# A change to a kernel

A Trainium2 kernel in raw Bass. Each change is traced through the code before it is run; then its result is given, and at the end why.

## The kernel

This version passes the check below.

~~~python
from contextlib import ExitStack
import concourse.bass as bass
from concourse import mybir
F32 = mybir.dt.float32
F32R = mybir.dt.float32r
ALU = mybir.AluOpType
ACT = mybir.ActivationFunctionType
AX_X = mybir.AxisListType.X
P = 128
GROUP = 8
WARM = (9, 3, 5, 9, 4, 4, 0)
def adaln_ffn(nc, x, cond, W0, b0, W1, b1, W2, b2, weight, bias_k, W_base, b_base, A_w, B_w,
              router_w, cores, out):
    BATCH, CH, D = x.shape
    KC = W2.shape[1]
    O = W_base.shape[0]
    E, R, _ = cores.shape
    SPT = P // CH
    TILES = BATCH * CH // P
    GROUPS = TILES // GROUP
    DC = D // P
    OH = O // 2
    SM = R + E
    COLS = (OH + SM, OH)
    SCALING = 2.0
    AC = 8
    STACK = 3 * KC
    assert E * R == P and O % 2 == 0 and D % P == 0 and TILES % GROUP == 0 and BATCH == P
    HIGH, MIDDLE, LOW, BIAS = 0, 32, 64, 96
    YBUFS = 4
    NBIAS = 5
    x_t = x.rearrange("(g j s) c d -> g j (s c) d", j=GROUP, s=SPT)
    out_t = out.rearrange("(g j s) c d -> g j (s c) d", j=GROUP, s=SPT)
    with ExitStack() as ctx:
        def sb(name, shape, dt=F32):
            return ctx.enter_context(nc.sbuf_tensor(name, shape, dt))
        def ps(name, shape):
            return ctx.enter_context(nc.psum_tensor(name, shape, F32))
        def sem(name):
            return ctx.enter_context(nc.semaphore(name))
        ident = sb("ident", [P, P])
        ones_r = sb("ones_r", [P, P], F32R)
        gelu_one = sb("gelu_one", [P, 1])
        cond_sb = sb("cond_sb", [P, P])
        condT = sb("condT", [P, P])
        W0_sb = sb("W0_sb", [P, P])
        W1_sb = sb("W1_sb", [P, P])
        W2_sb = sb("W2_sb", [P, KC])
        b0_col = sb("b0_col", [P, 1])
        b1_col = sb("b1_col", [P, 1])
        b2_bc = sb("b2_bc", [P, KC])
        h1T = sb("h1T", [P, P])
        h2T = sb("h2T", [P, P])
        clog = sb("clog", [P, KC])
        cnmax = sb("cnmax", [P, 1])
        cexp = sb("cexp", [P, KC])
        csum = sb("csum", [P, 1])
        crinv = sb("crinv", [P, 1])
        att = sb("att", [P, KC])
        att_h = sb("att_h", [P, KC], F32R)
        att3 = sb("att3", [P, 3, KC])
        attS = sb("attS", [STACK, P], F32R)
        kw = sb("kw", [KC, CH + 1, CH])
        kw_h = sb("kw_h", [KC, CH + 1, CH], F32R)
        kw_l = sb("kw_l", [KC, CH + 1, CH], F32R)
        kwS = sb("kwS", [STACK, CH + 1, CH], F32R)
        ablk = sb("ablk", [P, TILES, SPT, CH])
        aggb_hl = sb("aggb_hl", [P, 2, CH], F32R)
        aggb_col = sb("aggb_col", [P, TILES])
        bias_rows = sb("bias_rows", [P, TILES * P])
        Wb_sb = sb("Wb_sb", [P, O // P, D])
        ar_sb = sb("ar_sb", [SM, D])
        Bw_sb = sb("Bw_sb", [P, O // P, R])
        bb_row = sb("bb_row", [1, O])
        cores_sb = sb("cores_sb", [P, R])
        WT_h = sb("WT_h", [P, DC, 2, COLS[0]], F32R)
        WT_l = sb("WT_l", [P, DC, 2, COLS[0]], F32R)
        wsum_s = sb("wsum_s", [P, SM])
        wsum_parts = sb("wsum_parts", [P, O // P, DC])
        scrap = sb("scrap", [P, O // P, P])
        wsum_col = sb("wsum_col", [P, O // P])
        wsum_a = sb("wsum_a", [SM, 1])
        wsum_hl = sb("wsum_hl", [O // P, 2, P], F32R)
        bb_hl = sb("bb_hl", [1, 2, O], F32R)
        core_h = sb("core_h", [P, BIAS], F32R)
        core_l = sb("core_l", [P, BIAS], F32R)
        tail_w = sb("tail_w", [P, O], F32R)
        x_sb = sb("x_sb", [P, GROUP, D])
        yT_h = sb("yT_h", [P, YBUFS, DC, P], F32R)
        yT_l = sb("yT_l", [P, YBUFS, DC, P], F32R)
        small = sb("small", [P, SM])
        nmax = sb("nmax", [P, 1])
        eprob = sb("eprob", [P, E])
        esum = sb("esum", [P, 1])
        rinv = sb("rinv", [P, 1])
        z = sb("z", [P, E, R])
        zT_h = sb("zT_h", [P, P], F32R)
        zT_l = sb("zT_l", [P, P], F32R)
        tail_s = sb("tail_s", [P, 2, P], F32R)
        out_sb = sb("out_sb", [P, GROUP, O])
        pm = [ps("pm0", [P, 2, 512]), ps("pm1", [P, 2, 512])]
        pq = ps("pq", [P, 2, 512])
        px = ps("px", [P, 512])
        pz = ps("pz", [P, 512])
        pzT = pz[:, 0:P]
        pmT = pz[0:BIAS, P:2 * P]
        agg_banks = [pq[:], pm[1][:], pm[0][:], pq[:]]
        w_banks = [pm[0][:, 0], pm[0][:, 1], pm[1][:, 0], pm[1][:, 1]]
        arT = px[:, 0:DC * SM]
        bwT = pm[1][0:R, 1]
        wsumT = pm[1][0:O // P, 0, 0:P]
        wsum_bc = pz[:, P:P + SM]
        def pm_of(g, j):
            return pq if last_tile(g, j) else pm[j % 2]
        def yT_bank(g, j):
            return pq[:, 1] if is_tile(g, j, 1) else px[:]
        ld_cond, ld_w0, ld_w1, ld_w2 = sem("ld_cond"), sem("ld_w0"), sem("ld_w1"), sem("ld_w2")
        ld_b0, ld_b1, ld_b2, ld_kw = sem("ld_b0"), sem("ld_b1"), sem("ld_b2"), sem("ld_kw")
        ld_ar, ld_bw, ld_bb = sem("ld_ar"), sem("ld_bw"), sem("ld_bb")
        ld_wb = [sem(f"ld_wb{k}") for k in range(DC)]
        ld_cores = sem("ld_cores")
        ld_x = [sem(f"ld_x{j}") for j in range(GROUP)]
        stored = [sem(f"stored{j}") for j in range(GROUP)]
        rows_back = sem("rows_back")
        tail_rows = sem("tail_rows")
        ones_set, zeros_set, ablk_zero_d, ablk_zero_p = (
            sem("ones_set"), sem("zeros_set"), sem("ablk_zero_d"), sem("ablk_zero_p"))
        ident_ok, tail_s_set = sem("ident_ok"), sem("tail_s_set")
        condT_ps, condT_ok = sem("condT_ps"), sem("condT_ok")
        h1_ps, h1_ok, h2_ps, h2_ok = sem("h1_ps"), sem("h1_ok"), sem("h2_ps"), sem("h2_ok")
        clog_ps, clog_ok, cnmax_ok, cexp_ok = sem("clog_ps"), sem("clog_ok"), sem("cnmax_ok"), sem("cexp_ok")
        crinv_ok, att_ok, att3_ok, attT_ps, attS_ok = (
            sem("crinv_ok"), sem("att_ok"), sem("att3_ok"), sem("attT_ps"), sem("attS_ok"))
        kw_h_ok, kw_l_ok, kwS_back = sem("kw_h_ok"), sem("kw_l_ok"), sem("kwS_back")
        aggw_ps, ablk_a, ablk_d = sem("aggw_ps"), sem("ablk_a"), sem("ablk_d")
        aggb_ps, aggb_hl_ok, aggb_col_ok = sem("aggb_ps"), sem("aggb_hl_ok"), sem("aggb_col_ok")
        arT_ps, arT_h_ok, arT_l_ok = sem("arT_ps"), sem("arT_h_ok"), sem("arT_l_ok")
        wT_ps, wT_h_ok, wT_l_ok = sem("wT_ps"), sem("wT_h_ok"), sem("wT_l_ok")
        wsum_parts_ok, wsum_last_ok, wsum_a_ok, wsum_col_ok, wsum_ps = (
            sem("wsum_parts_ok"), sem("wsum_last_ok"), sem("wsum_a_ok"), sem("wsum_col_ok"), sem("wsum_ps"))
        wsum_h_ok, wsum_l_ok, wsum_s_ok = sem("wsum_h_ok"), sem("wsum_l_ok"), sem("wsum_s_ok")
        bb_h_ok, bb_l_ok = sem("bb_h_ok"), sem("bb_l_ok")
        bwT_ps, bwT_h_ok, bwT_l_ok = sem("bwT_ps"), sem("bwT_h_ok"), sem("bwT_l_ok")
        core_h_ok, core_l_ok = sem("core_h_ok"), sem("core_l_ok")
        yT_ps, yT_h_ok, yT_l_ok = sem("yT_ps"), sem("yT_h_ok"), sem("yT_l_ok")
        u_ps = sem("u_ps")
        small_ok, nmax_ok, eprob_ok, rinv_ok, z_ok = (
            sem("small_ok"), sem("nmax_ok"), sem("eprob_ok"), sem("rinv_ok"), sem("z_ok"))
        zT_ps, zT_h_ok, zT_l_ok = sem("zT_ps"), sem("zT_h_ok"), sem("zT_l_ok")
        mT_ps, mT_h_ok, mT_l_ok = sem("mT_ps"), sem("mT_h_ok"), sem("mT_l_ok")
        brow_ok = sem("brow_ok")
        tail_ps = [sem("tail_ps0"), sem("tail_ps1")]
        final_ok = [sem("final_ok0"), sem("final_ok1")]
        block = ctx.enter_context(nc.Block())
        def tile_of(g, j):
            return g * GROUP + j
        def nth_of_parity(g, j):
            return g * (GROUP // 2) + j // 2
        def wait_past(eng, semaphore, n):
            if not (isinstance(n, int) and n <= 0):
                eng.wait_ge(semaphore, n)
        def back(g, j, n):
            return (g, j - n) if j >= n else (g - 1, j - n + GROUP)
        def ahead(g, j, n):
            return (g, j + n) if j + n < GROUP else (g + 1, j + n - GROUP)
        def real(g, j):
            return not isinstance(g, int) or 0 <= tile_of(g, j) < TILES
        def is_tile(g, j, t):
            return isinstance(g, int) and tile_of(g, j) == t
        def first(g, j):
            return is_tile(g, j, 0)
        def last_tile(g, j):
            return is_tile(g, j, TILES - 1)
        def run(eng, step, closing=None):
            for j in range(GROUP):
                step(0, j)
            with eng.Fori(1, GROUPS - 1) as g:
                for j in range(GROUP):
                    step(g, j)
            for j in range(GROUP - 2 if closing else GROUP):
                step(GROUPS - 1, j)
            if closing:
                closing()
            else:
                step(GROUPS, 0)
        @block.sync
        def _(sp):
            def load_wb(k):
                sp.dma_start(Wb_sb[:, :, k * P:(k + 1) * P],
                             W_base[:, k * P:(k + 1) * P].rearrange("(c p) d -> p c d", p=P)).then_inc(ld_wb[k], 16)
            def stack_kw(n, part):
                sp.dma_start(kwS[n * KC:(n + 1) * KC].bitcast(F32), part[:].bitcast(F32)).then_inc(kwS_back, 16)
            def load_x(g, j):
                sp.dma_start(x_sb[:, j, :], x_t[g, j]).then_inc(ld_x[j], 16)
            sp.dma_start(cond_sb[:], cond).then_inc(ld_cond, 16)
            sp.dma_start(W0_sb[:], W0).then_inc(ld_w0, 16)
            sp.dma_start(kw[:, 0:CH, :], weight.rearrange("k o i one -> k o (i one)")).then_inc(ld_kw, 16)
            sp.dma_start(kw[:, CH, :], bias_k).then_inc(ld_kw, 16)
            sp.dma_start(W1_sb[:], W1).then_inc(ld_w1, 16)
            load_wb(0)
            sp.dma_start(ar_sb[0:R, :], A_w).then_inc(ld_ar, 16)
            sp.dma_start(ar_sb[R:SM, :], router_w).then_inc(ld_ar, 16)
            load_wb(1)
            sp.wait_ge(kw_h_ok, 1)
            stack_kw(0, kw_h)
            stack_kw(1, kw_h)
            sp.wait_ge(kw_l_ok, 1)
            stack_kw(2, kw_l)
            load_wb(2)
            load_wb(3)
            load_x(0, 0)
            load_x(0, 1)
            load_x(0, 2)
            load_x(0, 3)
            sp.wait_ge(zeros_set, 1)
            sp.wait_ge(bb_l_ok, 1)
            sp.dma_start(tail_w[BIAS + 3:BIAS + NBIAS, :].bitcast(F32),
                         bb_hl[:].rearrange("p r o -> p (r o)").bitcast(F32)).then_inc(tail_rows, 16)
            sp.wait_ge(aggb_hl_ok, 2)
            for r, part in enumerate((0, 1, 0)):
                sp.dma_start(bias_rows[BIAS + r:BIAS + r + 1, :],
                             aggb_hl[:, part, :].bitcast(F32)).then_inc(rows_back, 16)
            load_x(0, 4)
            sp.wait_ge(wsum_h_ok, 1)
            sp.wait_ge(wsum_l_ok, 1)
            for r, part in enumerate((0, 0, 1)):
                sp.dma_start(tail_w[BIAS + r:BIAS + r + 1, :].bitcast(F32),
                             wsum_hl[:, part, :].bitcast(F32)).then_inc(tail_rows, 16)
            for j in range(5, GROUP):
                load_x(0, j)
            def store(g, j):
                n = nth_of_parity(g, j)
                if last_tile(g, j):
                    for h in range(2):
                        cols = slice(h * OH, (h + 1) * OH)
                        sp.wait_ge(final_ok[j % 2], n + h + 1)
                        sp.dma_start(out_t[g, j][:, cols], out_sb[:, j, cols]).then_inc(stored[j], 16)
                else:
                    sp.wait_ge(final_ok[j % 2], n + 1)
                    sp.dma_start(out_t[g, j], out_sb[:, j, :]).then_inc(stored[j], 16)
            def step(g, j):
                if real(g, j):
                    store(g, j)
                    if real(g + 1, j):
                        sp.wait_ge(yT_ps, tile_of(g, j) + 1)
                        load_x(g + 1, j)
            run(sp, step)
            for j in range(GROUP):
                sp.wait_ge(stored[j], 16 * (GROUPS + (1 if j == GROUP - 1 else 0)))
        @block.gpsimd
        def _(pool):
            pool.memset(ident[:], 0.0).then_inc(ident_ok, 1)
            pool.wait_ge(ident_ok, 1)
            pool.affine_select(out=ident[:], in_=ident[:], compare_op=ALU.not_equal, fill=1.0, base=0,
                               pattern=[[-1, P]], channel_multiplier=1).then_inc(ident_ok, 1)
            pool.dma_start(b0_col[:], b0.unsqueeze(1)).then_inc(ld_b0, 16)
            pool.dma_start(b1_col[:], b1.unsqueeze(1)).then_inc(ld_b1, 16)
            pool.dma_start(W2_sb[:], W2).then_inc(ld_w2, 16)
            pool.dma_start(b2_bc[:], b2.unsqueeze(0).to_broadcast([P, KC])).then_inc(ld_b2, 16)
            pool.dma_start(Bw_sb[:], B_w.rearrange("(c p) r -> p c r", p=P)).then_inc(ld_bw, 16)
            pool.dma_start(bb_row[:], b_base.unsqueeze(0)).then_inc(ld_bb, 16)
            pool.dma_start(cores_sb[:], cores.rearrange("e r q -> (e r) q")).then_inc(ld_cores, 16)
            pool.wait_ge(ident_ok, 2)
            pool.memset(ablk[:, TILES // 2:TILES], 0.0).then_inc(ablk_zero_p, 1)
            pool.wait_ge(ablk_zero_p, 1)
            pool.memset(core_h[:].bitcast(F32), 0.0)
            pool.memset(core_l[:].bitcast(F32), 0.0)
            pool.memset(tail_w[:].bitcast(F32), 0.0).then_inc(zeros_set, 1)
            pool.wait_ge(zeros_set, 1)
            pool.memset(tail_s[BIAS:P].bitcast(F32), 1.0).then_inc(tail_s_set, 1)
            pool.wait_ge(tail_s_set, 1)
            pool.wait_ge(ld_bb, 16)
            pool.tensor_copy(bb_hl[0:1, 0, :], bb_row[:]).then_inc(bb_h_ok, 1)
            pool.wait_ge(bb_h_ok, 1)
            pool.tensor_tensor(bb_hl[0:1, 1, :], bb_row[:], bb_hl[0:1, 0, :].bitcast(F32),
                               ALU.subtract).then_inc(bb_l_ok, 1)
            pool.wait_ge(bb_l_ok, 1)
            pool.wait_ge(rows_back, 16 * 3)
            def bias_rows_of(g, j):
                m = tile_of(g, j)
                par = j % 2
                wait_past(pool, brow_ok, m)
                wait_past(pool, tail_ps[par], 2 * nth_of_parity(g, j))
                pool.tensor_copy(tail_s[BIAS:BIAS + 3, par, :],
                                 bias_rows[BIAS:BIAS + 3, bass.ds(m * P, P)]).then_inc(brow_ok, 1)
            for j in range(GROUP):
                bias_rows_of(0, j)
            with pool.Fori(1, GROUPS) as g:
                for j in range(GROUP):
                    bias_rows_of(g, j)
        @block.tensor
        def _(pe):
            def mix(g, j):
                t = tile_of(g, j)
                pe.wait_ge(ld_x[j], 16 * (g + 1))
                if not is_tile(g, j, 1):
                    wait_past(pe, yT_l_ok, t)
                moving = ablk[:, bass.ds(t, 1), :, :].rearrange("p t s o -> p (t s o)")
                for k in range(DC):
                    last = pe.matmul(yT_bank(g, j)[:, k * P:(k + 1) * P], x_sb[:, j, k * P:(k + 1) * P], moving,
                                     start=True, stop=True)
                last.then_inc(yT_ps, 1)
            def product(g, j, half, k0=0, k1=DC):
                par = j % 2
                if half == 0 and not last_tile(g, j):
                    wait_past(pe, final_ok[par], nth_of_parity(g, j))
                for k in range(k0, k1):
                    if first(g, j) and half == 0:
                        pe.wait_ge(wT_l_ok, k + 1)
                    for n, (s, w) in enumerate(((yT_h, WT_h), (yT_h, WT_l), (yT_l, WT_h))):
                        last = pe.matmul(pm_of(g, j)[:, half, 0:COLS[half]], s[:, j % YBUFS, k, :],
                                         w[:, k, half, 0:COLS[half]],
                                         start=(k == 0 and n == 0), stop=(k == DC - 1 and n == 2))
                if half == 0:
                    last.then_inc(u_ps, 1)
            def z_transpose(g, j):
                m = tile_of(g, j)
                pe.wait_ge(z_ok, m + 1)
                pe.transpose(pzT, z[:].rearrange("p e r -> p (e r)"), ident[:]).then_inc(zT_ps, 1)
            def core_product(g, j):
                pe.wait_ge(zT_l_ok, tile_of(g, j) + 1)
                for n, (s, w) in enumerate(((core_h, zT_h), (core_h, zT_l), (core_l, zT_h))):
                    last = pe.matmul(pmT, s[:], w[:], start=(n == 0), stop=(n == 2))
                last.then_inc(mT_ps, 1)
            def tail(g, j):
                m = tile_of(g, j)
                par = j % 2
                pe.wait_ge(mT_l_ok, m + 1)
                for half in range(2):
                    pe.matmul(pm_of(g, j)[:, half, 0:OH], tail_s[:, par, :],
                              tail_w[:, half * OH:(half + 1) * OH],
                              start=False, stop=True, skip_group_check=True).then_inc(tail_ps[par], 1)
            def keep_busy(n, bank=pq[:, 0]):
                for _ in range(n):
                    pe.transpose(bank[:, 0:P], ident[:], ident[:])
            def transposes_w(k):
                pe.wait_ge(ld_wb[k], 16)
                for c in range(O // P):
                    last = pe.transpose(w_banks[k][:, c * P:(c + 1) * P],
                                        Wb_sb[:, c, k * P:(k + 1) * P], ident[:])
                last.then_inc(wT_ps, 1)
            pe.wait_ge(ident_ok, 2)
            keep_busy(WARM[0])
            pe.wait_ge(ld_cond, 16)
            pe.transpose(pz[:, 0:P], cond_sb[:], ident[:]).then_inc(condT_ps, 1)
            keep_busy(WARM[1])
            pe.wait_ge(ld_w0, 16)
            pe.wait_ge(condT_ok, 1)
            pe.matmul(pz[:, P:2 * P], W0_sb[:], condT[:], start=True, stop=True).then_inc(h1_ps, 1)
            keep_busy(WARM[2])
            pe.wait_ge(ld_w1, 16)
            pe.wait_ge(h1_ok, 1)
            pe.matmul(pz[:, 0:P], W1_sb[:], h1T[:], start=True, stop=True).then_inc(h2_ps, 1)
            pe.wait_ge(ld_w2, 16)
            pe.wait_ge(h2_ok, 1)
            pe.matmul(pz[:, P:P + KC], h2T[:], W2_sb[:], start=True, stop=True).then_inc(clog_ps, 1)
            transposes_w(0)
            pe.wait_ge(ld_ar, 32)
            for k in range(DC):
                last = pe.transpose(arT[:, k * SM:(k + 1) * SM], ar_sb[:, k * P:(k + 1) * P], ident[0:SM, 0:SM])
            last.then_inc(arT_ps, 1)
            keep_busy(WARM[3])
            pe.wait_ge(att3_ok, 2)
            pe.transpose(pz[0:STACK, 0:P], att3[:].rearrange("p n k -> p (n k)"), ident[:]).then_inc(attT_ps, 1)
            transposes_w(1)
            pe.wait_ge(kwS_back, 16 * 3)
            pe.wait_ge(attS_ok, 1)
            for n, banks in enumerate(agg_banks):
                if n == 2:
                    pe.wait_ge(arT_l_ok, 1)
                    keep_busy(WARM[4], px)
                    pe.wait_ge(wT_l_ok, 2)
                if n == 3:
                    pe.matmul(pz[:, 2 * P:2 * P + CH], attS[:], kwS[:, CH, :], start=True, stop=True)
                    pe.matmul(pz[0:CH, 3 * P:4 * P], kwS[:, CH, :], attS[:], start=True, stop=True)
                    pe.wait_ge(wsum_a_ok, 1)
                    pe.matmul(wsum_bc, wsum_a[:].to_broadcast([SM, P]), ident[0:SM, 0:SM],
                              start=True, stop=True).then_inc(aggb_ps, 1)
                    keep_busy(WARM[5], px)
                    pe.wait_ge(ablk_a, 1)
                for c in range(AC):
                    last = pe.matmul(banks[0:CH, c // 4, (c % 4) * P:(c % 4 + 1) * P], kwS[:, n * AC + c, :], attS[:],
                                     start=True, stop=True)
                last.then_inc(aggw_ps, 1)
            pe.wait_ge(ablk_d, 1)
            transposes_w(2)
            transposes_w(3)
            keep_busy(WARM[6], px)
            pe.wait_ge(ablk_a, 3)
            pe.wait_ge(ablk_d, 2)
            mix(0, 0)
            mix(0, 1)
            def transposes_bw():
                pe.wait_ge(ld_bw, 16)
                for c in range(O // P):
                    last = pe.transpose(bwT[:, c * P:(c + 1) * P], Bw_sb[:, c, :], ident[:])
                last.then_inc(bwT_ps, 1)
            def column_sums():
                pe.wait_ge(wsum_col_ok, 1)
                pe.transpose(wsumT, wsum_col[:], ident[:]).then_inc(wsum_ps, 1)
            def step(g, j):
                r = back(g, j, 1)
                if first(*r):
                    pe.wait_ge(wsum_l_ok, 1)
                    pe.wait_ge(yT_l_ok, 2)
                if first(g, j):
                    pe.wait_ge(yT_l_ok, 1)
                product(g, j, 0)
                if first(g, j):
                    transposes_bw()
                if first(*r):
                    pe.wait_ge(core_l_ok, 1)
                if real(*r):
                    core_product(*r)
                if real(*ahead(g, j, 2)):
                    mix(*ahead(g, j, 2))
                if first(g, j):
                    column_sums()
                if first(*r):
                    pe.wait_ge(tail_rows, 64)
                if first(*r):
                    pe.wait_ge(bwT_l_ok, 1)
                product(g, j, 1, 0, 1)
                if real(*r):
                    tail(*r)
                product(g, j, 1, 1, DC)
                if first(g, j):
                    pe.wait_ge(aggb_col_ok, SPT)
                z_transpose(g, j)
            def closing():
                y, a, b = ((GROUPS - 1, GROUP - n) for n in (3, 2, 1))
                product(*a, 0)
                core_product(*y)
                product(*b, 0)
                tail(*y)
                z_transpose(*a)
                product(*a, 1)
                core_product(*a)
                product(*b, 1)
                tail(*a)
                z_transpose(*b)
                core_product(*b)
                tail(*b)
            run(pe, step, closing)
        @block.scalar
        def _(act):
            def high_yT(g, j):
                act.wait_ge(yT_ps, tile_of(g, j) + 1)
                act.activation(yT_h[:, j % YBUFS].rearrange("p c t -> p (c t)"), yT_bank(g, j), ACT.Copy).then_inc(yT_h_ok, 1)
            def exps(g, j):
                act.wait_ge(nmax_ok, tile_of(g, j) + 1)
                act.activation(eprob[:], small[:, R:SM], ACT.Exp, bias=nmax[:, 0:1],
                               accum_out=esum[:, 0:1]).then_inc(eprob_ok, 1)
            def high_zT(g, j):
                act.wait_ge(zT_ps, tile_of(g, j) + 1)
                act.activation(zT_h[:], pzT, ACT.Copy).then_inc(zT_h_ok, 1)
            def high_mT(g, j):
                act.wait_ge(mT_ps, tile_of(g, j) + 1)
                wait_past(act, tail_ps[j % 2], 2 * nth_of_parity(g, j))
                act.activation(tail_s[0:BIAS, j % 2, :], pmT, ACT.Copy).then_inc(mT_h_ok, 1)
            def high_w(k):
                act.wait_ge(wT_ps, k + 1)
                act.activation(WT_h[:, k, :, 0:OH], w_banks[k].rearrange("p (h o) -> p h o", h=2),
                               ACT.Copy).then_inc(wT_h_ok, 1)
            def block_diagonal(n, b0=0, b1=2):
                act.wait_ge(aggw_ps, n + 1)
                c0, c1 = n * AC + b0 * AC // 2, n * AC + b1 * AC // 2
                from_ps = agg_banks[n][0:CH, b0:b1].rearrange("p b (c t s) -> p t (b c) s", c=AC // 2, s=SPT)
                for s in range(SPT):
                    last = act.activation(ablk[s * CH:(s + 1) * CH, :, s, c0:c1], from_ps[:, :, :, s],
                                          ACT.Copy)
                last.then_inc(ablk_a, 1)
            act.wait_ge(ones_set, 1)
            act.activation(gelu_one[:], ones_r[:, 0:1].bitcast(F32), ACT.Gelu)
            act.wait_ge(ld_b0, 16)
            act.wait_ge(h1_ps, 1)
            act.activation(h1T[:], pz[:, P:2 * P], ACT.Gelu, bias=b0_col[:, 0:1]).then_inc(h1_ok, 1)
            act.wait_ge(ld_b1, 16)
            act.wait_ge(h2_ps, 1)
            act.activation(h2T[:], pz[:, 0:P], ACT.Gelu, bias=b1_col[:, 0:1]).then_inc(h2_ok, 1)
            act.wait_ge(cnmax_ok, 1)
            act.activation(cexp[:], clog[:], ACT.Exp, bias=cnmax[:, 0:1], accum_out=csum[:, 0:1]).then_inc(cexp_ok, 1)
            high_w(0)
            act.wait_ge(arT_ps, 1)
            act.activation(WT_h[:, :, 0, OH:OH + SM], arT.rearrange("p (c s) -> p c s", c=DC),
                           ACT.Copy).then_inc(arT_h_ok, 1)
            act.wait_ge(attT_ps, 1)
            act.activation(attS[:], pz[0:STACK, 0:P], ACT.Copy).then_inc(attS_ok, 1)
            high_w(1)
            act.wait_ge(ablk_zero_d, 1)
            act.wait_ge(ablk_zero_p, 1)
            block_diagonal(0)
            block_diagonal(2)
            block_diagonal(3, 0, 1)
            high_w(2)
            high_w(3)
            high_yT(0, 0)
            high_yT(0, 1)
            act.wait_ge(ld_wb[DC - 1], 16)
            for c in range(O // P):
                act.activation(scrap[:, c, :], Wb_sb[:, c, (DC - 1) * P:DC * P], ACT.Copy,
                               accum_out=wsum_parts[:, c, DC - 1:DC]).then_inc(wsum_last_ok, 1)
            def low_rank_weights():
                act.wait_ge(bwT_ps, 1)
                act.wait_ge(zeros_set, 1)
                for row in (HIGH, MIDDLE):
                    act.activation(tail_w[row:row + R, :], bwT, ACT.Copy,
                                   scale=SCALING).then_inc(bwT_h_ok, 1)
                act.wait_ge(ld_cores, 16)
                act.activation(core_h[:].rearrange("p (n c) -> p n c", n=3)[:, :, 0:R],
                               cores_sb[:].unsqueeze(1).to_broadcast([P, 3, R]), ACT.Copy).then_inc(core_h_ok, 1)
            def step(g, j):
                r = back(g, j, 1)
                if real(*r):
                    high_zT(*r)
                if last_tile(g, j):
                    exps(g, j)
                if real(*r):
                    high_mT(*r)
                if real(g, j) and not last_tile(g, j):
                    exps(g, j)
                if first(g, j):
                    act.wait_ge(wsum_ps, 1)
                    act.activation(wsum_hl[:, 0, :], wsumT, ACT.Copy).then_inc(wsum_h_ok, 1)
                if real(*ahead(g, j, 2)):
                    high_yT(*ahead(g, j, 2))
                if first(g, j):
                    low_rank_weights()
            run(act, step)
        @block.vector
        def _(dve):
            def low(out_, whole, high):
                return dve.tensor_tensor(out_, whole, high.bitcast(F32), ALU.subtract)
            def low_yT(g, j):
                dve.wait_ge(yT_h_ok, tile_of(g, j) + 1)
                low(yT_l[:, j % YBUFS].rearrange("p c t -> p (c t)"), yT_bank(g, j),
                    yT_h[:, j % YBUFS].rearrange("p c t -> p (c t)")).then_inc(yT_l_ok, 1)
            def small_columns(g, j):
                m = tile_of(g, j)
                wait_past(dve, z_ok, m)
                dve.wait_ge(u_ps, m + 1)
                dve.scalar_tensor_tensor(out=small[:], in0=wsum_s[:], scalar=aggb_col[:, bass.ds(m, 1)],
                                         in1=pm_of(g, j)[:, 0, OH:OH + SM],
                                         op0=ALU.mult, op1=ALU.add).then_inc(small_ok, 1)
                dve.wait_ge(small_ok, m + 1)
                dve.tensor_reduce(nmax[:], small[:, R:SM], AX_X, ALU.max, negate=True).then_inc(nmax_ok, 1)
            def routed(g, j):
                m = tile_of(g, j)
                dve.wait_ge(eprob_ok, m + 1)
                dve.reciprocal(rinv[:], esum[:]).then_inc(rinv_ok, 1)
                wait_past(dve, zT_ps, m)
                dve.wait_ge(rinv_ok, m + 1)
                dve.scalar_tensor_tensor(out=z[:], in0=small[:, 0:R].unsqueeze(1).to_broadcast([P, E, R]),
                                         scalar=rinv[:, 0:1], in1=eprob[:].unsqueeze(2).to_broadcast([P, E, R]),
                                         op0=ALU.mult, op1=ALU.mult).then_inc(z_ok, 1)
            def low_zT(g, j):
                dve.wait_ge(zT_h_ok, tile_of(g, j) + 1)
                low(zT_l[:], pzT, zT_h[:]).then_inc(zT_l_ok, 1)
            def low_mT(g, j):
                dve.wait_ge(brow_ok, tile_of(g, j) + 1)
                dve.wait_ge(mT_h_ok, tile_of(g, j) + 1)
                low(tail_s[MIDDLE:MIDDLE + R, j % 2, :], pz[MIDDLE:MIDDLE + R, P:2 * P],
                    tail_s[MIDDLE:MIDDLE + R, j % 2, :]).then_inc(mT_l_ok, 1)
            def final(g, j):
                par = j % 2
                n = nth_of_parity(g, j)
                wait_past(dve, stored[j], 16 * g)
                if last_tile(g, j):
                    for h in range(2):
                        cols = slice(h * OH, (h + 1) * OH)
                        dve.wait_ge(tail_ps[par], 2 * n + h + 1)
                        dve.tensor_tensor(out_sb[:, j, cols], pm_of(g, j)[:, h, 0:OH], x_sb[:, j, cols],
                                          ALU.add).then_inc(final_ok[par], 1)
                else:
                    dve.wait_ge(tail_ps[par], 2 * (n + 1))
                    dve.tensor_tensor(out_sb[:, j, :].rearrange("p (h o) -> p h o", h=2), pm_of(g, j)[:, :, 0:OH],
                                      x_sb[:, j, :].rearrange("p (h o) -> p h o", h=2),
                                      ALU.add).then_inc(final_ok[par], 1)
            def low_w(k):
                dve.wait_ge(wT_h_ok, k + 1)
                low(WT_l[:, k, :, 0:OH], w_banks[k].rearrange("p (h o) -> p h o", h=2),
                    WT_h[:, k, :, 0:OH]).then_inc(wT_l_ok, 1)
            def sum_w(k):
                dve.wait_ge(ld_wb[k], 16)
                dve.tensor_reduce(wsum_parts[:, :, k], Wb_sb[:, :, k * P:(k + 1) * P], AX_X,
                                  ALU.add).then_inc(wsum_parts_ok, 1)
            def block_diagonal(n, b0=0, b1=2):
                dve.wait_ge(aggw_ps, n + 1)
                c0, c1 = n * AC + b0 * AC // 2, n * AC + b1 * AC // 2
                from_ps = agg_banks[n][0:CH, b0:b1].rearrange("p b (c t s) -> p t (b c) s", c=AC // 2, s=SPT)
                for s in range(SPT):
                    last = dve.tensor_copy(ablk[s * CH:(s + 1) * CH, :, s, c0:c1], from_ps[:, :, :, s])
                last.then_inc(ablk_d, 1)
            dve.memset(ones_r[:].bitcast(F32), 1.0).then_inc(ones_set, 1)
            dve.memset(ablk[:, 0:TILES // 2], 0.0).then_inc(ablk_zero_d, 1)
            dve.wait_ge(condT_ps, 1)
            dve.tensor_copy(condT[:], pz[:, 0:P]).then_inc(condT_ok, 1)
            dve.wait_ge(ld_kw, 32)
            dve.tensor_copy(kw_h[:], kw[:]).then_inc(kw_h_ok, 1)
            dve.wait_ge(kw_h_ok, 1)
            low(kw_l[:], kw[:], kw_h[:]).then_inc(kw_l_ok, 1)
            sum_w(0)
            dve.wait_ge(ld_b2, 16)
            dve.wait_ge(clog_ps, 1)
            dve.tensor_tensor(clog[:], pz[:, P:P + KC], b2_bc[:], ALU.add).then_inc(clog_ok, 1)
            dve.wait_ge(clog_ok, 1)
            dve.tensor_reduce(cnmax[:], clog[:], AX_X, ALU.max, negate=True).then_inc(cnmax_ok, 1)
            dve.wait_ge(ld_ar, 32)
            dve.tensor_reduce(wsum_a[:], ar_sb[:], AX_X, ALU.add).then_inc(wsum_a_ok, 1)
            dve.wait_ge(cexp_ok, 1)
            dve.reciprocal(crinv[:], csum[:]).then_inc(crinv_ok, 1)
            dve.wait_ge(crinv_ok, 1)
            dve.tensor_scalar(att_h[:], cexp[:], crinv[:, 0:1], None, ALU.mult).then_inc(att_ok, 1)
            dve.tensor_scalar(att[:], cexp[:], crinv[:, 0:1], None, ALU.mult).then_inc(att_ok, 1)
            dve.wait_ge(att_ok, 2)
            dve.tensor_copy(att3[:, 0::2, :], att_h[:].bitcast(F32).unsqueeze(1).to_broadcast([P, 2, KC])
                            ).then_inc(att3_ok, 1)
            low(att3[:, 1, :], att[:], att_h[:]).then_inc(att3_ok, 1)
            low_w(0)
            dve.wait_ge(arT_h_ok, 1)
            low(WT_l[:, :, 0, OH:OH + SM], arT.rearrange("p (c s) -> p c s", c=DC),
                WT_h[:, :, 0, OH:OH + SM]).then_inc(arT_l_ok, 1)
            sum_w(1)
            low_w(1)
            dve.wait_ge(ablk_zero_d, 1)
            dve.wait_ge(ablk_zero_p, 1)
            block_diagonal(1)
            sum_w(2)
            block_diagonal(3, 1, 2)
            low_w(2)
            low_w(3)
            low_yT(0, 0)
            dve.wait_ge(aggb_ps, 1)
            dve.tensor_copy(aggb_hl[:, 0, :], pz[:, 2 * P:2 * P + CH]).then_inc(aggb_hl_ok, 1)
            dve.wait_ge(aggb_hl_ok, 1)
            low(aggb_hl[:, 1, :], pz[:, 2 * P:2 * P + CH], aggb_hl[:, 0, :]).then_inc(aggb_hl_ok, 1)
            for s in range(SPT):
                dve.tensor_copy(aggb_col[s * CH:(s + 1) * CH, :],
                                pz[0:CH, 3 * P:4 * P].rearrange("p (t s) -> p s t", s=SPT)[:, s, :]
                                ).then_inc(aggb_col_ok, 1)
            dve.tensor_copy(wsum_s[:], wsum_bc).then_inc(wsum_s_ok, 1)
            low_yT(0, 1)
            dve.wait_ge(wsum_parts_ok, DC - 1)
            dve.wait_ge(wsum_last_ok, O // P)
            dve.tensor_reduce(wsum_col[:], wsum_parts[:], AX_X, ALU.add).then_inc(wsum_col_ok, 1)
            dve.wait_ge(wsum_s_ok, 1)
            dve.wait_ge(aggb_col_ok, SPT)
            def low_rank_weights():
                dve.wait_ge(bwT_h_ok, 2)
                dve.scalar_tensor_tensor(out=tail_w[LOW:LOW + R, :], in0=bwT, scalar=SCALING,
                                         in1=tail_w[HIGH:HIGH + R, :].bitcast(F32),
                                         op0=ALU.mult, op1=ALU.subtract).then_inc(bwT_l_ok, 1)
                dve.wait_ge(core_h_ok, 1)
                low(core_l[:, 0:R], cores_sb[:], core_h[:, 0:R])
                for row in (MIDDLE, LOW):
                    last = low(core_l[:, row:row + R], cores_sb[:], core_h[:, 0:R])
                last.then_inc(core_l_ok, 1)
            def step(g, j):
                r = back(g, j, 1)
                if real(*r):
                    low_zT(*r)
                if real(g, j):
                    small_columns(g, j)
                if last_tile(g, j):
                    routed(g, j)
                if real(*r):
                    low_mT(*r)
                if first(g, j):
                    dve.wait_ge(wsum_h_ok, 1)
                    low(wsum_hl[:, 1, :], wsumT, wsum_hl[:, 0, :]).then_inc(wsum_l_ok, 1)
                if real(g, j) and not last_tile(g, j):
                    routed(g, j)
                if real(*r):
                    final(*r)
                if real(*ahead(g, j, 2)):
                    low_yT(*ahead(g, j, 2))
                if first(g, j):
                    low_rank_weights()
            run(dve, step)
_INS = ['x', 'cond_128', 'L0_cond_W0', 'L0_cond_b0', 'L0_cond_W1', 'L0_cond_b1', 'L0_cond_W2', 'L0_cond_b2',
        'L0_cond_weight', 'L0_cond_bias_k', 'L0_ffn_W_base', 'L0_ffn_b_base', 'L0_ffn_A_w', 'L0_ffn_B_w',
        'L0_ffn_router_w', 'L0_ffn_cores']
def kernel(**inputs):
    import numpy as _np
    import concourse.bacc as _bacc
    from concourse import mybir as _mybir
    from concourse.bass_utils import run_bass_kernel_spmd as _run
    nc = _bacc.Bacc("TRN2", target_bir_lowering=False, num_devices=1)
    arrays, args = {}, []
    for name in _INS:
        a = _np.ascontiguousarray(inputs[name])
        arrays[f"in_{name}_dram"] = a
        args.append(nc.dram_tensor(f"in_{name}_dram", a.shape, _mybir.dt.from_np(a.dtype), kind="ExternalInput").ap())
    out = nc.dram_tensor("out_0_dram", inputs['x'].shape, _mybir.dt.float32, kind="ExternalOutput").ap()
    adaln_ffn(nc, *args, out)
    r = _run(nc, [arrays], core_ids=[0])
    return r.results[0]["out_0_dram"]
~~~

## The check

Each version is built for the chip and then run in the instruction-level simulator with its race detector on. The run must end, and the outputs must be finite and agree with the reference within bounds. A version can fail by a data race, a semaphore race, a deadlock, NaN or inf, wrong values, a read of memory that it has not written, or a refusal by the build. The simulator fills memory that was never written with NaN and refuses most reads of bytes that still belong to an earlier tile. The race detector takes semaphore waits and drains, with what follows from them, as order. Queue order serves between TensorE's matmuls and transposes, except in the row-tile case below; on another engine it does not order a compute instruction's write after an earlier compute instruction's read, whatever the distance. It also counts as data races, when nothing orders them, two engines on one PSUM bank and 32-partition quadrant, reads included; two matmuls from different row tiles of one tiling mode into one bank and quadrant; and two Pool instructions in which different Q7 cores both read or both write the same 16 partitions, the cores being counted from each operand's start partition. A wait on an engine's compute instruction covers its earlier compute instructions. Most reads of SBUF or PSUM bytes last written under another tensor's name are refused, padding included.

## Change 1, to the kernel above

~~~diff
--- before.py
+++ after.py
@@ -8,7 +8,7 @@
 AX_X = mybir.AxisListType.X
 P = 128
 GROUP = 8
-WARM = (9, 3, 5, 9, 4, 4, 0)
+WARM = (9, 3, 2, 9, 4, 4, 0, 6)
 def adaln_ffn(nc, x, cond, W0, b0, W1, b1, W2, b2, weight, bias_k, W_base, b_base, A_w, B_w,
               router_w, cores, out):
     BATCH, CH, D = x.shape
@@ -106,10 +106,10 @@
         pmT = pz[0:BIAS, P:2 * P]
         agg_banks = [pq[:], pm[1][:], pm[0][:], pq[:]]
         w_banks = [pm[0][:, 0], pm[0][:, 1], pm[1][:, 0], pm[1][:, 1]]
-        arT = px[:, 0:DC * SM]
+        arT = pz[:, P:P + DC * SM]
         bwT = pm[1][0:R, 1]
         wsumT = pm[1][0:O // P, 0, 0:P]
-        wsum_bc = pz[:, P:P + SM]
+        wsum_bc = pz[:, 0:SM]
         def pm_of(g, j):
             return pq if last_tile(g, j) else pm[j % 2]
         def yT_bank(g, j):
@@ -198,8 +198,6 @@
             sp.dma_start(kw[:, CH, :], bias_k).then_inc(ld_kw, 16)
             sp.dma_start(W1_sb[:], W1).then_inc(ld_w1, 16)
             load_wb(0)
-            sp.dma_start(ar_sb[0:R, :], A_w).then_inc(ld_ar, 16)
-            sp.dma_start(ar_sb[R:SM, :], router_w).then_inc(ld_ar, 16)
             load_wb(1)
             sp.wait_ge(kw_h_ok, 1)
             stack_kw(0, kw_h)
@@ -257,11 +255,13 @@
             pool.dma_start(b1_col[:], b1.unsqueeze(1)).then_inc(ld_b1, 16)
             pool.dma_start(W2_sb[:], W2).then_inc(ld_w2, 16)
             pool.dma_start(b2_bc[:], b2.unsqueeze(0).to_broadcast([P, KC])).then_inc(ld_b2, 16)
+            pool.wait_ge(ident_ok, 2)
+            pool.memset(ablk[:, TILES // 2:TILES], 0.0).then_inc(ablk_zero_p, 1)
+            pool.dma_start(ar_sb[0:R, :], A_w).then_inc(ld_ar, 16)
+            pool.dma_start(ar_sb[R:SM, :], router_w).then_inc(ld_ar, 16)
             pool.dma_start(Bw_sb[:], B_w.rearrange("(c p) r -> p c r", p=P)).then_inc(ld_bw, 16)
             pool.dma_start(bb_row[:], b_base.unsqueeze(0)).then_inc(ld_bb, 16)
             pool.dma_start(cores_sb[:], cores.rearrange("e r q -> (e r) q")).then_inc(ld_cores, 16)
-            pool.wait_ge(ident_ok, 2)
-            pool.memset(ablk[:, TILES // 2:TILES], 0.0).then_inc(ablk_zero_p, 1)
             pool.wait_ge(ablk_zero_p, 1)
             pool.memset(core_h[:].bitcast(F32), 0.0)
             pool.memset(core_l[:].bitcast(F32), 0.0)
@@ -351,14 +351,11 @@
             pe.wait_ge(ld_w1, 16)
             pe.wait_ge(h1_ok, 1)
             pe.matmul(pz[:, 0:P], W1_sb[:], h1T[:], start=True, stop=True).then_inc(h2_ps, 1)
+            keep_busy(WARM[7])
             pe.wait_ge(ld_w2, 16)
             pe.wait_ge(h2_ok, 1)
             pe.matmul(pz[:, P:P + KC], h2T[:], W2_sb[:], start=True, stop=True).then_inc(clog_ps, 1)
             transposes_w(0)
-            pe.wait_ge(ld_ar, 32)
-            for k in range(DC):
-                last = pe.transpose(arT[:, k * SM:(k + 1) * SM], ar_sb[:, k * P:(k + 1) * P], ident[0:SM, 0:SM])
-            last.then_inc(arT_ps, 1)
             keep_busy(WARM[3])
             pe.wait_ge(att3_ok, 2)
             pe.transpose(pz[0:STACK, 0:P], att3[:].rearrange("p n k -> p (n k)"), ident[:]).then_inc(attT_ps, 1)
@@ -367,15 +364,11 @@
             pe.wait_ge(attS_ok, 1)
             for n, banks in enumerate(agg_banks):
                 if n == 2:
-                    pe.wait_ge(arT_l_ok, 1)
                     keep_busy(WARM[4], px)
                     pe.wait_ge(wT_l_ok, 2)
                 if n == 3:
                     pe.matmul(pz[:, 2 * P:2 * P + CH], attS[:], kwS[:, CH, :], start=True, stop=True)
                     pe.matmul(pz[0:CH, 3 * P:4 * P], kwS[:, CH, :], attS[:], start=True, stop=True)
-                    pe.wait_ge(wsum_a_ok, 1)
-                    pe.matmul(wsum_bc, wsum_a[:].to_broadcast([SM, P]), ident[0:SM, 0:SM],
-                              start=True, stop=True).then_inc(aggb_ps, 1)
                     keep_busy(WARM[5], px)
                     pe.wait_ge(ablk_a, 1)
                 for c in range(AC):
@@ -385,11 +378,19 @@
             pe.wait_ge(ablk_d, 1)
             transposes_w(2)
             transposes_w(3)
+            pe.wait_ge(ld_ar, 32)
+            for k in range(DC):
+                last = pe.transpose(arT[:, k * SM:(k + 1) * SM], ar_sb[:, k * P:(k + 1) * P], ident[0:SM, 0:SM])
+            last.then_inc(arT_ps, 1)
             keep_busy(WARM[6], px)
             pe.wait_ge(ablk_a, 3)
             pe.wait_ge(ablk_d, 2)
             mix(0, 0)
             mix(0, 1)
+            pe.wait_ge(wsum_a_ok, 1)
+            pe.wait_ge(arT_l_ok, 1)
+            pe.matmul(wsum_bc, wsum_a[:].to_broadcast([SM, P]), ident[0:SM, 0:SM],
+                      start=True, stop=True).then_inc(aggb_ps, 1)
             def transposes_bw():
                 pe.wait_ge(ld_bw, 16)
                 for c in range(O // P):
@@ -436,9 +437,10 @@
                 z_transpose(*a)
                 product(*a, 1)
                 core_product(*a)
-                product(*b, 1)
+                product(*b, 1, 0, DC - 1)
                 tail(*a)
                 z_transpose(*b)
+                product(*b, 1, DC - 1, DC)
                 core_product(*b)
                 tail(*b)
             run(pe, step, closing)
@@ -481,9 +483,6 @@
             act.wait_ge(cnmax_ok, 1)
             act.activation(cexp[:], clog[:], ACT.Exp, bias=cnmax[:, 0:1], accum_out=csum[:, 0:1]).then_inc(cexp_ok, 1)
             high_w(0)
-            act.wait_ge(arT_ps, 1)
-            act.activation(WT_h[:, :, 0, OH:OH + SM], arT.rearrange("p (c s) -> p c s", c=DC),
-                           ACT.Copy).then_inc(arT_h_ok, 1)
             act.wait_ge(attT_ps, 1)
             act.activation(attS[:], pz[0:STACK, 0:P], ACT.Copy).then_inc(attS_ok, 1)
             high_w(1)
@@ -494,6 +493,11 @@
             block_diagonal(3, 0, 1)
             high_w(2)
             high_w(3)
+            act.wait_ge(arT_ps, 1)
+            act.activation(WT_h[:, :, 0, OH:OH + SM], arT.rearrange("p (c s) -> p c s", c=DC),
+                           ACT.Copy).then_inc(arT_h_ok, 1)
+            act.activation(scrap[0:SM].rearrange("p c d -> p (c d)"), ar_sb[:], ACT.Copy,
+                           accum_out=wsum_a[:, 0:1]).then_inc(wsum_a_ok, 1)
             high_yT(0, 0)
             high_yT(0, 1)
             act.wait_ge(ld_wb[DC - 1], 16)
@@ -605,8 +609,6 @@
             dve.tensor_tensor(clog[:], pz[:, P:P + KC], b2_bc[:], ALU.add).then_inc(clog_ok, 1)
             dve.wait_ge(clog_ok, 1)
             dve.tensor_reduce(cnmax[:], clog[:], AX_X, ALU.max, negate=True).then_inc(cnmax_ok, 1)
-            dve.wait_ge(ld_ar, 32)
-            dve.tensor_reduce(wsum_a[:], ar_sb[:], AX_X, ALU.add).then_inc(wsum_a_ok, 1)
             dve.wait_ge(cexp_ok, 1)
             dve.reciprocal(crinv[:], csum[:]).then_inc(crinv_ok, 1)
             dve.wait_ge(crinv_ok, 1)
@@ -617,9 +619,6 @@
                             ).then_inc(att3_ok, 1)
             low(att3[:, 1, :], att[:], att_h[:]).then_inc(att3_ok, 1)
             low_w(0)
-            dve.wait_ge(arT_h_ok, 1)
-            low(WT_l[:, :, 0, OH:OH + SM], arT.rearrange("p (c s) -> p c s", c=DC),
-                WT_h[:, :, 0, OH:OH + SM]).then_inc(arT_l_ok, 1)
             sum_w(1)
             low_w(1)
             dve.wait_ge(ablk_zero_d, 1)
@@ -629,6 +628,9 @@
             block_diagonal(3, 1, 2)
             low_w(2)
             low_w(3)
+            dve.wait_ge(arT_h_ok, 1)
+            low(WT_l[:, :, 0, OH:OH + SM], arT.rearrange("p (c s) -> p c s", c=DC),
+                WT_h[:, :, 0, OH:OH + SM]).then_inc(arT_l_ok, 1)
             low_yT(0, 0)
             dve.wait_ge(aggb_ps, 1)
             dve.tensor_copy(aggb_hl[:, 0, :], pz[:, 2 * P:2 * P + CH]).then_inc(aggb_hl_ok, 1)
@@ -659,6 +661,8 @@
                 r = back(g, j, 1)
                 if real(*r):
                     low_zT(*r)
+                if last_tile(*r):
+                    final(*back(g, j, 2))
                 if real(g, j):
                     small_columns(g, j)
                 if last_tile(g, j):
@@ -670,7 +674,7 @@
                     low(wsum_hl[:, 1, :], wsumT, wsum_hl[:, 0, :]).then_inc(wsum_l_ok, 1)
                 if real(g, j) and not last_tile(g, j):
                     routed(g, j)
-                if real(*r):
+                if real(*r) and not last_tile(g, j):
                     final(*r)
                 if real(*ahead(g, j, 2)):
                     low_yT(*ahead(g, j, 2))
~~~

### Trace

1. The diff in order:
   - `WARM` gains an eighth entry, and entry 2 drops from 5 to 2.
   - `arT` moves from `px` to `pz[:, P:P + DC*SM]`. `wsum_bc` moves from `pz[:, P:P+SM]` to `pz[:, 0:SM]`.
   - The two `ar_sb` loads leave the sync queue for the Pool queue, after the `ablk` half memset; `ld_ar` still counts to 32.
   - On TensorE, `keep_busy(WARM[7])` appears before the `clog` product. The `arT` transposes move behind `transposes_w(3)`. The `arT_l_ok` wait leaves the n=2 branch. The `wsum_bc` product moves behind `mix(0, 1)`.
   - In `closing`, the last K chunk of `product(*b, 1)` goes behind `z_transpose(*b)`.
   - On ScalarE, the `arT` copy moves behind `high_w(3)`, and a new `activation` writes `scrap[0:SM]` and `wsum_a`.
   - On VectorE, the `wsum_a` reduce disappears, the low part of `arT` moves behind `low_w(3)`, and `final` of the second-to-last tile moves one step later.

2. Shapes. Four `agg_banks` times `AC` = 8 give CH = 32, so SPT = 4 and TILES = 32. GROUPS = 4. Four `w_banks` give DC = 4 and D = 512, and the residual addition gives O = 512. R is not printed. The zero padding of `core_h` (three 32-column blocks, R filled) points to R of 16 or 8, with SM = 24. Then `arT` is 96 columns, `pz[:, 128:224]`, clear of `pz[:, 256:288]`. R = 32 would reach column 272, but then the `core_h` zeroing would serve nothing. The printed lines favour 24.

3. Do the `arT` transposes meet another engine in the `pz` bank? Its last earlier reader is ScalarE's `attS` copy, and TensorE passed `pe.wait_ge(attS_ok, 1)`. VectorE's `clog` read precedes `att3_ok` 2, also passed. ScalarE reads after `arT_ps`, and VectorE reads after `arT_h_ok`. Meanwhile TensorE writes `px` and `pq[:, 1]` in the two mixes. It returns to `pz` only after `pe.wait_ge(arT_l_ok, 1)`. No two engines overlap there. The transposes clear written bits of the bank, not data, so the two `aggb` products at columns 256 and 384 stay readable.

4. `wsum_bc` at `pz[:, 0:24]` overlaps `pzT`. Can `z_transpose(0, 0)` overwrite it before VectorE copies it? The transpose waits for `z_ok` 1. That follows `small_columns(0, 0)`, which sits behind `dve.wait_ge(wsum_s_ok, 1)`. The copy is finished by then. VectorE's `aggb` reads all start after `aggb_ps`, and the wait `aggb_col_ok` >= 4 stands before the transpose as well. `core_product(0, 0)` is later still.

5. The removed `arT_l_ok` wait at n=2 guarded `keep_busy(4, px)`. Now `px` has no reader before `high_yT(0, 0)`, which waits for `yT_ps` 1. `pm[0]` at n=2 still has `wT_l_ok` >= 2. `transposes_w(2)` and `transposes_w(3)` still stand behind `ablk_d` 1. `keep_busy(6)` writes `pq[:, 0]` before any aggregate exists. Each is closed by a printed line.

6. Are the small columns of `WT_h` and `WT_l` ready for `product(0, 0, 0)`, which reads 280 columns? `wT_l_ok` no longer covers them, since the `arT` copies come after `high_w(3)` and `low_w(3)`. The `arT_l_ok` wait before the `wsum_bc` product does, with `arT_h_ok` behind it.

7. `ar_sb`: ScalarE's new read has no direct `ld_ar` wait. It does follow `act.wait_ge(arT_ps, 1)`, and TensorE waited for `ld_ar` 32 before those transposes. Both loads must be complete at 32. The rows 0:R and R:SM are both written. `wsum_a` is written by the accumulator output and read after `wsum_a_ok`. Input and output are both [24, 512] float32 in SBUF, with D = O.

8. Deadlock at startup: VectorE reaches `aggb_ps` after `low_yT(0, 0)`. TensorE needs `wsum_a_ok` and `arT_l_ok`. ScalarE supplies the first after `arT_ps`, and VectorE supplies the second before its own `aggb_ps` wait. `mix(0, 1)` has no `yT_l_ok` wait. Sync has issued x tiles 0 to 3 before waiting for `aggb_hl_ok`. Pool's loads need only `ident_ok`. There is no cycle.

9. `scrap` is written by `scrap[0:SM]` and then by `scrap[:, c, :]`, both on ScalarE. Is there a wait between them that implies the first has finished? `yT_ps` 1 and 2 come from mixes issued before TensorE waits for `wsum_a_ok`; they depend on `ablk_a` 3, which is older. `ld_wb[3]` says nothing either. So no semaphore orders these two writes. `scrap` is never read, so it is a write after a write, with two `high_yT` activations between. The PSUM page of the Trainium skill calls ScalarE's queue strict FIFO. The check text denies queue order for a write after an earlier read; this pair contains no read. Values cannot suffer. Whether the detector reports such a pair remains the open risk.

10. `closing`: b = (3, 7) uses `pq`. Chunks 0 to 2 of half 1 run, then `tail(a)` into `pm[0]`, the transpose into `pz`, then chunk 3. Nothing else starts a group in `pq[:, 1]`, so accumulation continues, and `tail(b)` follows. `z_transpose(b)` still follows `mT_l_ok` for a, so VectorE is out of `pz`.

11. VectorE's end: step (3, 7) skips `final(3, 6)`. Step (4, 0) has r = (3, 7), and `back(4, 0, 2)` = (3, 6), so it runs exactly once, before `final(3, 7)`. In step (0, 0), r is tile -1; in the loop `is_tile` is false for a register. A middle trip such as g=2, j=3 still finishes j=2. Does TensorE need the delayed `final_ok[0]`? Only `product` half 0 of a non-last tile waits on it, and none remains. `final(3, 6)` needs `tail(a)`, which needs `low_mT(3, 6)`, issued in step (3, 7). Its reads of `pm[0]` meet only writes to `pq` and `pz`. The stores keep their counts: parity 0 ends at 16, and parity 1 at 17 with the split tile.

12. Weighing: the bank moves, operand moves and late reorder all close. The riskiest new access is the `scrap[0:SM]` write before the full `scrap[:, c, :]` writes. It rests on ScalarE's FIFO queue and the absence of any reader, not on a semaphore. The width of `arT` rests on SM = 24. The forecast is a pass, with a data race on `scrap` as the main alternative.

Verdict before the run: it passes the check (chance of passing: 69 in 100).

### Result

The version failed with a data race.

~~~text
RaceCondition: Single-core race (core 0)
WRITE(scrap) without proper synchronization with prior op WRITE(scrap) which is Activation instruction #23, but this WRITE is only synchronized with Activation instructions through #19.
Prior Instruction I-1691 : ACT Activation out=[dt.float32@scrap_set:[[512, 24], [1, 512]], dt.float32@wsum_a_set:[[1, 24], [1, 1]]] in=[dt.float32@ar_sb_set:[[512, 24], [1, 512]], 0, 1, 0] func=ActivationFunctionType.Copy  update:S[wsum_a_ok]++1
Current Instruction I-1697 : ACT Activation wait:S[ld_wb3]>=16 out=[dt.float32@scrap_set:[[512, 128], [1, 128]], dt.float32@wsum_parts_set+3:[[16, 128], [1, 1]]] in=[dt.float32@Wb_sb_set+384:[[2048, 128], [1, 128]], 0, 1, 0] func=ActivationFunctionType.Copy  update:S[wsum_last_ok]++1
~~~

## Trying a fix

Step 9 found it: I-1691 (Activation #23, 24 partitions by 512) and I-1697 (the `scrap[:, c, :]` write) both write `scrap`, ordered only through #19. I-1697 waits solely for `ld_wb3`. ScalarE must also wait for `wsum_a_ok`, which I-1691 already raises.

~~~diff
--- before.py
+++ after.py
@@ -502,4 +502,5 @@
             high_yT(0, 1)
             act.wait_ge(ld_wb[DC - 1], 16)
+            act.wait_ge(wsum_a_ok, 1)
             for c in range(O // P):
                 act.activation(scrap[:, c, :], Wb_sb[:, c, (DC - 1) * P:DC * P], ACT.Copy,
~~~

`wsum_a_ok` rises once, when the activation that writes `scrap[0:SM]` completes, so the wait orders all four later `scrap[:, c, :]` writes, which are disjoint among themselves. The increment comes from an earlier ScalarE instruction that needs only `arT_ps`, so no cycle arises, and no count changes. The remaining risk is a second fault hidden behind this one, in the `pz` moves or the new closing order; both trace as ordered. Chance of passing: 90 in 100.

The patched version passed the check.

The run confirms that waiting for `wsum_a_ok` ends the race and that no second fault appears in the simulator; the patched version was not run on a chip. The wait orders the overlapping writes. Since a wait on an engine's compute instruction covers its earlier compute instructions, it also places the loop after the ScalarE instructions before I-1691. The bank moves and the closing order passed only together.

## Why change 1 failed

The check's text decides: waits and drains are order, and queue order serves only between TensorE instructions, so two overlapping ScalarE writes need a wait or a drain, or an order that follows from one. Before the change the loop alone wrote `scrap`, in disjoint columns.

On a chip only the checker objects: nothing reads `scrap`, so neither write order can change a result. The PSUM page's strict FIFO does not show that an earlier activation has completed when a later one writes.

The trace in hindsight. Step 9 found the exact pair and rightly said "no semaphore orders these two writes". It went wrong in the weighing: "The check text denies queue order for a write after an earlier read; this pair contains no read." It took that sentence as the whole rule and passed over the grant of queue order to TensorE alone. The lack of a reader bears on values, not on a detector that compares accesses.

Step 9 also leaned on "strict FIFO", which speaks of the queue and does not show that an earlier activation has completed. Step 12 then ranked a certain missing order as an open risk and forecast a pass.

The message's 24 partitions confirm the guess of SM = 24 in step 2. Of the deciding steps, 3, 4, 6 and 11 hold on a recount, and the patched version keeps the code they cover.

To carry over. When an added instruction on an engine other than TensorE dumps an unwanted result into an existing scratch buffer, check that a wait or a drain, or what follows from one, orders it against every overlapping write, even on the same engine and with no reader.
